# A change to a kernel

A Trainium2 kernel in raw Bass. Each change is traced through the code before it is run; then its result is given, and at the end why.

## The inputs

From the reference program:

~~~python
kernel_name = 'mk_early_fusion_d1_tok_img768_r4_543e65'
~~~

The reference program's inputs, by name, type and shape:

~~~text
x: float32 [32, 3, 224, 224]
txt: float32 [32, 77, 192]
L0_tok_w: float32 [192, 768]
L0_tok_b: float32 [192]
L0_tok_cls_token: float32 [1, 1, 192]
L0_tok_pos_embedding: float32 [1, 730, 192]
L0_attn_qkv_w: float32 [576, 192]
L0_attn_qkv_b: float32 [576]
L0_attn_qkv_B: float32 [576, 192]
L0_attn_proj_w: float32 [192, 192]
L0_attn_proj_b: float32 [192]
L0_attn_proj_B: float32 [192, 192]
L0_ffn_slot_params: float32 [192, 8, 4]
L0_ffn_scale: float32 []
L0_ffn_W_down: float32 [8, 192, 24]
L0_ffn_b_down: float32 [8, 24]
L0_ffn_W_up: float32 [8, 24, 192]
L0_ffn_b_up: float32 [8, 192]
~~~

## The kernel

This version passes the check below. Parts that the changes do not touch are left out, as marked.

~~~python
from contextlib import ExitStack
import concourse.bass as bass
from concourse import mybir
ALU = mybir.AluOpType
ACT = mybir.ActivationFunctionType
AX = mybir.AxisListType
F32 = mybir.dt.float32
BF16 = mybir.dt.bfloat16
C, IMG, P, S, D = 3, 224, 16, 8, 192
G = (IMG - P) // S + 1
BG = IMG // S
TXT = 77
NH, HD = 12, 16
NEXP, SLOTS, HID = 8, 4, 24
NS = NEXP * SLOTS
N = G * G + 1 + TXT
NT = 7
# ... lines 18 to 23 left out
NP = N + 1
HF = NP // 2
KB = 6
KR = KB * HD
KS = KR + 2
NG = NH // 4
UNITS = NG * NT
TILES = UNITS * 4
# ... lines 32 to 44 stand in the diff
    m_filled=86, m_drained=84, m_chain=2, shift_ready=1,
    c_filled=21, c_drained=21, c_chain=25, ln2_pool=8, x2_ready=1, disp_exp=1, comb_exp=1, diag_ready=1,
    hidden_ready=1, out_written=80,
)
def early_fusion(nc, B, t, scr_parts, scr_shift, out):
    with ExitStack() as ctx:
        def sb(name, shape, dt=F32):
            return ctx.enter_context(nc.sbuf_tensor(name, shape, dt))
        sem = {name: ctx.enter_context(nc.semaphore(name)) for name in PER}
        params_loaded = ctx.enter_context(nc.semaphore("params_loaded"))
# ... lines 55 to 77 left out
        held = sb("held", [1, 8])
# ... lines 79 to 87 left out
        f = sb("f", [96, 2, NP])
        r = sb("r", [96, 2, NP])
        parts = sb("parts", [96, 2, 3, NP], BF16)
# ... lines 91 to 96 stand in the diff
        probs = sb("probs", [TL, 2, 4, NP])
        den = sb("den", [128, NP])
        rec = sb("rec", [128, NP])
        oT = sb("oT", [128, NG, NP])
# ... lines 101 to 128 left out
        y = sb("y", [TL, NT, D])
        ps_s = ctx.enter_context(nc.psum_tensor("ps_s", [128, 2, 2, 512], F32))
# ... lines 131 to 144 stand in the diff
        quads = [(half, ts) for half in range(2) for ts in ((0, 1, 2, 3), (4, 5, 6))]
        block = ctx.enter_context(nc.Block())
        @block.sync
        def _(sp):
            load = lambda dst, src: sp.dma_start(dst, src).then_inc(params_loaded, 16)
            load(w_conv[:], t["w_conv"])
# ... lines 151 to 156 left out
            load(ident[:], t["ident"])
            load(w_p[:], t["w_p"])
            load(slots[:], t["slots"])
            load(scale_c[:], t["slot_scale"].partition_broadcast(96))
            load(w_down[:], t["w_down"])
            load(b_down[:], t["b_down"])
# ... lines 163 to 177 stand in the diff
                sp.dma_start(h[TGL + 1:TL, half, NT - 1, :], src[TX * (NT - 1):]).then_inc(sem["txt_loaded"], 16)
# ... lines 179 to 186 stand in the diff
                for first, dst, which in ((0, Qs, Q_PARTS), (2, Ks, K_PARTS)):
                    src = scr_parts[first:first + 2].rearrange("c (h d) s n -> d (c h) s n", d=HD)
                    for b, part in enumerate(which):
                        sp.dma_start(dst[HD * b:HD * b + HD, half], src[:, 4 * g:4 * g + 4, part])\
                            .then_inc(sem[signal], 16)
            def load_shift(g, half):
                sp.dma_start(Qs[KR:KS, half], scr_shift[:, 4 * g:4 * g + 4])\
                    .then_inc(sem[f"shift_loaded_{g}"], 16)
# ... lines 195 to 212 stand in the diff
                put(dst[0:1], y[TGL:TGL + 1, NT - 1])
# ... lines 214 to 216 left out
            sp.wait_ge(setup_done, 1)
            for half in range(2):
# ... lines 219 to 225 stand in the diff
                    load_txt(i + 1, 1 - parity)
# ... lines 227 to 246 stand in the diff
                step(2 * j + 1, True, True, True, 1)
# ... lines 248 to 252 left out
            sp.wait_ge(sem["out_written"], PER["out_written"] * B)
        @block.tensor
        def _(pe):
# ... lines 256 to 265 stand in the diff
                        o = bank[0:g * G, n * D:n * D + D]
                        for q, (dr, dc) in enumerate(((0, 0), (0, 1), (1, 0), (1, 1))):
                            last = mm(o, xa[:, dc, G * (r0 + dr):G * (r0 + dr + g)], w_conv[:, q],
                                      start=(q == 0), stop=False, skip_group_check=True)
                        for dr in range(2):
                            last = mm(o, xb[:, G * (r0 + dr):G * (r0 + dr + g)], w_conv[:, 4 + dr],
                                      start=False, stop=(dr == 1), skip_group_check=True)
# ... lines 273 to 279 stand in the diff
                                                   xn[0:rows(tile), tile, 96 * hf:96 * hf + 96],
                                                   ident[0:rows(tile), 0:rows(tile)])
                    last.then_inc(sem["a_filled"], 1)
                elif k < 16:
                    c, hf = divmod(k - 8, 2)
                    for kk in range(2):
# ... lines 286 to 293 stand in the diff
                                      w_v[0:kp, kk], start=(kk == 0), stop=(kk == 1), skip_group_check=True)
# ... lines 295 to 311 stand in the diff
                                                   x2[0:rows(tile), tile, 96 * hf:96 * hf + 96],
                                                   ident[0:rows(tile), 0:rows(tile)])
                elif k < 10:
                    hf = k - 8
                    for kk in range(2):
                        last = mm(bank[0:NS, 0:HF], slots[:, kk], x2T[:, kk, hf * HF:hf * HF + HF],
                                  start=(kk == 0), stop=(kk == 1))
                elif k == 10:
                    for tile in range(NT):
                        for kk in range(2):
# ... lines 322 to 333 stand in the diff
                elif k == 14:
                    for hf in range(2):
                        for tile in range(NT):
                            m = rows(tile)
                            last = mm(bank[0:96, hf * NS:hf * NS + NS], x2[0:m, tile, 96 * hf:96 * hf + 96],
                                      disp[0:m, tile], start=(tile == 0), stop=(tile == NT - 1), skip_group_check=True)
                elif k == 15:
                    for m in range(2):
                        for kk in range(2):
# ... lines 343 to 349 stand in the diff
                    for n, tile in enumerate(pairs[k - 17]):
                        last = mm(bank[0:TL, n * D:n * D + D], cT[:, TS * tile:TS * tile + TL], yt[:],
                                  start=True, stop=True, skip_group_check=True)
                last.then_inc(sem["c_filled"], 1)
            def scores(b, unit, heads, half):
# ... lines 355 to 364 stand in the diff
                    last.then_inc(sem["s_filled"], 1)
# ... lines 366 to 376 stand in the diff
                                  probs[0:m, (half + unit) % 2, j, hf * HF:hf * HF + HF],
# ... lines 378 to 402 stand in the diff
                    last.then_inc(sem["m_filled"], 1)
            def step(i, prep, att, fin, parity):
                if att:
                    scores(i, 0, range(4), parity)
                for s in range(UNITS):
                    if att and s + 1 < UNITS:
                        scores(i, s + 1, (0, 1), parity)
                    if fin and c_at[s]:
# ... lines 411 to 424 stand in the diff
            with pe.Fori(0, (B - 2) // 2) as j:
# ... lines 426 to 430 left out
        def _(act):
            def exps(b, unit, half):
                g, tile = divmod(unit, NT)
# ... lines 434 to 454 stand in the diff
            def step(i, prep, att, fin, parity):
                if att:
                    exps(i, 0, parity)
# ... lines 458 to 470 stand in the diff
            act.preload_act_table_set("natural_log_exp_and_others")
# ... lines 472 to 480 left out
        def _(dve):
# ... lines 482 to 490 left out
            V.memset(x2T[:, :, N:NP], 0.0)
            V.memset(Ks[KR:KS].rearrange("p a t d -> p (a t d)"), 1.0)
            V.memset(v[:, :, :, :, HD:HD + 1].rearrange("p a t g d -> p (a t g) d"), 1.0)
            V.memset(ps_o[:], 0.0)
            V.memset(neg[:], 0.0)
# ... lines 496 to 502 stand in the diff
            link(V.tensor_tensor(sq[:], slots[:], slots[:], ALU.mult))
            link(V.tensor_reduce(nrm[:], sq[:].rearrange("p k (e s) -> p k s e", e=NEXP), axis=AX.X, op=ALU.add))
# ... lines 505 to 507 left out
            link(V.tensor_scalar(nrm[:], nrm[:], scale_c[:], None, ALU.mult))
            for kk in range(2):
                last = V.tensor_tensor(slots[:, kk].rearrange("p (e s) -> p e s", e=NEXP),
                                       slots[:, kk].rearrange("p (e s) -> p e s", e=NEXP),
                                       nrm[:, kk].unsqueeze(1).to_broadcast([96, NEXP, SLOTS]), ALU.mult)
            last.then_inc(setup_done, 1)
# ... lines 514 to 524 stand in the diff
                    hf, tiles = quads[k - 4]
                    c0 = TS * tiles[0]
                    c1 = TS * tiles[-1] + rows(tiles[-1])
                    V.tensor_copy(xnT[0:96, hf, c0:c1], ps_a[0:96, 0:c1 - c0]).then_inc(sem["a_drained"], 1)
# ... lines 529 to 552 stand in the diff
                last.then_inc(sem[chain], 1)
            def normalise(dst, src, agg, factor, ready):
                for tile in range(NT):
                    last = V.tensor_scalar(dst[:, tile], src[:, tile], agg[:, tile, 0:1], factor[:, tile:tile + 1],
                                           ALU.subtract, ALU.mult)
                last.then_inc(sem[ready], 1)
# ... lines 559 to 589 stand in the diff
            step_count = [0]
# ... lines 591 to 599 stand in the diff
                    drained(V.tensor_tensor(h2[:, t0:t0 + n], ps_c[0:TL, 0:n * D].rearrange("p (t d) -> p t d", d=D),
                                            h[:, half, t0:t0 + n], ALU.add))
                elif k < 8:
                    hf, tiles = quads[k - 4]
                    c0 = TS * tiles[0]
                    c1 = TS * tiles[-1] + rows(tiles[-1])
                    drained(V.tensor_copy(x2T[:, hf, c0:c1], ps_c[0:96, 0:c1 - c0]))
                elif k < 10:
# ... lines 608 to 614 stand in the diff
                    chain(V.tensor_reduce(cmax[:], logits, axis=AX.X, op=ALU.max), c)
                    drained(V.tensor_tensor(lc[:], logits, cmax[:].unsqueeze(2).to_broadcast([TL, NT, NS]),
                                            ALU.subtract))
                elif k == 11:
                    drained(V.tensor_copy(disp[:].rearrange("p t s -> p (t s)"), ps_c[0:TL, 0:NT * NS]))
                elif k < 14:
# ... lines 621 to 624 left out
                elif k == 14:
                    drained(V.tensor_copy(xt[:].rearrange("p a s -> p (a s)"), ps_c[0:96, 0:2 * NS]))
# ... lines 627 to 648 stand in the diff
                chain(V.tensor_scalar(uc[:], u[:], 0.5 ** 0.5, ERF_MAX, ALU.mult, ALU.min), c)
                chain(V.tensor_scalar(uc[:], uc[:], -ERF_MAX, None, ALU.max), c)
                chain(V.tensor_tensor(u2[:], uc[:], uc[:], ALU.mult), c)
                chain(V.tensor_scalar(pn[:], u2[:], ERF_NUM[0], None, ALU.mult), c)
                for coef in ERF_NUM[1:-1]:
                    chain(V.scalar_tensor_tensor(pn[:], pn[:], coef, u2[:], ALU.add, ALU.mult), c)
# ... lines 655 to 659 left out
                chain(V.reciprocal(pd[:], pd[:]), c)
                chain(V.tensor_tensor(pn[:], pn[:], pd[:], ALU.mult), c)
                chain(V.scalar_tensor_tensor(pn[:], pn[:], 1.0, u[:], ALU.add, ALU.mult), c)
                V.scalar_tensor_tensor(hm[:], pn[:], 0.5, mask[:], ALU.mult, ALU.mult).then_inc(sem["hidden_ready"], 1)
            def step(i, prep, att, fin, parity):
                step_count[0] = 0
# ... lines 666 to 679 stand in the diff
                            carry(1)
                            for tile in range(NT):
                                last = V.bn_aggr(mv2[:, tile], st2[:, tile])
# ... lines 683 to 695 stand in the diff
                    if fin:
                        for k in c_at[s][1:]:
                            finish(i - 1, k, 1 - parity)
# ... lines 699 to 705 stand in the diff
                step(2 * j + 1, True, True, True, 1)
# ... lines 707 to 710 left out
        def _(pool):
            G_ = nc.gpsimd
            pool.wait_ge(setup_dve, 3)
# ... lines 714 to 722 stand in the diff
                    lambda: G_.tensor_tensor(ve2[:, 0:NT], mv2[:, :, 1], const[0:TL, 3, 0:NT], ALU.add),
                    lambda: G_.tensor_tensor(rstd2[:, 0:NT], ve2[:, 0:NT], const[0:TL, 0, 0:NT], ALU.pow),
                    lambda: G_.tensor_tensor(nr2[:, 0:NT], mv2[:, :, 1], const[0:TL, 5, 0:NT], ALU.mult),
                    lambda: G_.tensor_tensor(nr2[:, 0:NT], nr2[:, 0:NT], const[0:TL, 1, 0:NT], ALU.pow),
                    lambda: G_.tensor_tensor(nr2[:, 0:NT], nr2[:, 0:NT], rstd2[:, 0:NT], ALU.mult),
                    lambda: G_.tensor_tensor(nr2[:, 0:NT], nr2[:, 0:NT], const[0:TL, 4, 0:NT], ALU.add),
# ... lines 729 to 742 stand in the diff
                if fin:
                    layernorm2(i - 1)
                if prep:
# ... lines 746 to 755 left out
def kernel(**inputs):
    import numpy as np
# ... lines 758 to 764 stand in the diff
    w = inp["L0_tok_w"].reshape(D, C, 2, S, 2, S).transpose(2, 4, 1, 3, 5, 0).reshape(2, 2, C * S * S, D)
    w_conv = np.stack([w[0, 0, :128], w[0, 1, :128], w[1, 0, :128], w[1, 1, :128],
                       np.concatenate([w[0, 0, 128:], w[0, 1, 128:]]),
                       np.concatenate([w[1, 0, 128:], w[1, 1, 128:]])], axis=1)
# ... lines 769 to 782 left out
    arrays = {
# ... lines 784 to 786 left out
        "cls": np.concatenate([inp["L0_tok_cls_token"].reshape(1, 1, D), position[:1][None]], axis=1),
        "slots": halves(inp["L0_ffn_slot_params"].reshape(D, NS)),
        "slot_scale": inp["L0_ffn_scale"].reshape(1),
        "w_down": halves(inp["L0_ffn_W_down"].transpose(1, 0, 2).reshape(D, D)),
# ... lines 791 to 796 stand in the diff
    arrays = {f"in_{k}": np.ascontiguousarray(v) for k, v in arrays.items()}
    nc = bacc.Bacc("TRN2", target_bir_lowering=False, num_devices=1)
    nc.disable_value_cache = True
    t = {k[3:]: nc.dram_tensor(k, v.shape, mybir.dt.from_np(v.dtype), kind="ExternalInput").ap()
         for k, v in arrays.items()}
    scr_parts = nc.dram_tensor("scr_parts", [4, 96, 3, NP], BF16, kind="Internal").ap()
    scr_shift = nc.dram_tensor("scr_shift", [2, NH, NP], BF16, kind="Internal").ap()
# ... lines 804 to 807 left out
~~~

## The check

Each version is built for the chip and then run in the instruction-level simulator with its race detector on. The run must end, and the outputs must be finite and agree with the reference within bounds. A version can fail by a data race, a semaphore race, a deadlock, NaN or inf, wrong values, a read of memory that it has not written, or a refusal by the build. The simulator fills memory that was never written with NaN and refuses most reads of bytes that still belong to an earlier tile. The race detector takes semaphore waits and drains, with what follows from them, as order. Queue order serves between TensorE's matmuls and transposes, except in the row-tile case below; on another engine it does not order a compute instruction's write after an earlier compute instruction's read, whatever the distance. It also counts as data races, when nothing orders them, two engines on one PSUM bank and 32-partition quadrant, reads included; two matmuls from different row tiles of one tiling mode into one bank and quadrant; and two Pool instructions in which different Q7 cores both read or both write the same 16 partitions, the cores being counted from each operand's start partition. A wait on an engine's compute instruction covers its earlier compute instructions. Most reads of SBUF or PSUM bytes last written under another tensor's name are refused, padding included.

## Change 1, to the kernel above

~~~diff
--- before.py
+++ after.py
@@ -32,13 +32,14 @@
 Q_PARTS = (0, 0, 1, 1, 0, 2)
 K_PARTS = (0, 1, 0, 1, 2, 0)
 LN_EPS, L2_EPS = 1e-5, 1e-6
+LIMIT = 36.0
 ERF_NUM = (0.00022905065861350646, 0.0034082910107109506, 0.050955695062380861, 0.18520832239976145,
            1.128379143519084)
 ERF_DEN = (-1.1791602954361697e-7, 0.000023547966471313185, 0.0010179625278914885, 0.014070470171167667,
            0.11098505178285362, 0.49746925110067538, 1.0)
 ERF_MAX = 3.7439211627767994
 PER = dict(
-    x_loaded=48, txt_loaded=32, a_filled=20, a_drained=20, a_chain=2, ln1_pool=2, xn_ready=1,
+    x_loaded=48, txt_loaded=32, a_filled=21, a_drained=21, a_chain=2, bound_chain=3, flag_ready=1, flag_seen=3, ln1_pool=2, xn_ready=1,
     hi_ready=8, r_ready=8, mid_ready=4, parts_ready=4, parts_written_0=32, parts_written_1=32,
     group_loaded_0=192, group_loaded_1=192, group_loaded_2=192, m_loaded=384, shift_written=16,
     shift_loaded_0=16, shift_loaded_1=16, shift_loaded_2=16, s_filled=84, exp_done=84, pv_done=21, o_bcast=3, o_guess=6, o_chain=6, o_ready=3,
@@ -91,6 +92,11 @@
         Qs = sb("Qs", [KS, 2, 4, NP], BF16)
         Ks = sb("Ks", [KS, 2, 4, NP], BF16)
         v = sb("v", [TL, 2, NT, NH, HD + 1])
+        top = sb("top", [96, 4, 2])
+        bound = sb("bound", [96, 2])
+        most = sb("most", [1, 1])
+        flag = sb("flag", [1, 2], mybir.dt.int32)
+        head_rows = sb("head_rows_sb", [96, 6])
         mx = sb("mx", [TL, NT, NH])
         neg = sb("neg", [NH, NP])
         shift = sb("shift", [NH, 2, NP], BF16)
@@ -131,14 +137,14 @@
         ps_o = ctx.enter_context(nc.psum_tensor("ps_o", [128, 2, 512], F32))
         ps_a = ctx.enter_context(nc.psum_tensor("ps_a", [128, 512], F32))
         ps_c = ctx.enter_context(nc.psum_tensor("ps_c", [128, 512], F32))
-        def wait(eng, name, image, count):
+        def upto(name, image, count):
             value = image * PER[name] + count
-            if not isinstance(value, int) or value > 0:
-                eng.wait_ge(sem[name], value)
+            return max(value, 0) if isinstance(value, int) else value
         def rows(tile):
             return TL if tile == NT - 1 else TS
-        a_slot = [0, 1, 2, 3] + [5, 6, 7, 8] + list(range(9, 17)) + [17, 18, 19, 20]
-        a_at = {slot: k for k, slot in enumerate(a_slot)}
+        a_slot = [0, 1, 2, 3] + [5, 6, 7, 8] + list(range(9, 17)) + [17, 17, 18, 19, 20]
+        a_at = {slot: [k for k, at in enumerate(a_slot) if at == slot] for slot in range(UNITS)}
+        v_fill = {16: 0, 18: 1, 19: 2, 20: 3}
         c_slot = [0, 1, 2, 3] + [5, 6, 7, 8] + [9, 10, 10, 12, 12, 13, 14, 15, 16] + [17, 18, 19, 20]
         c_at = {slot: [k for k, at in enumerate(c_slot) if at == slot] for slot in range(UNITS)}
         pairs = [(0, 1), (2, 3), (4, 5), (6,)]
@@ -163,15 +169,16 @@
             load(w_up[:], t["w_up"])
             load(b_up[:], t["b_up"])
             load(mask[:], t["expert_mask"])
+            load(head_rows[:], t["head_rows"])
             def load_x(a):
-                wait(sp, "a_filled", a - 1, 4)
+                sp.wait_ge(sem["a_filled"], upto("a_filled", a - 1, 4))
                 src = t["x"][bass.ds(a, 1)].rearrange("a s p n -> p (a s) n")
                 sp.dma_start(xa[:], src[0:128]).then_inc(sem["x_loaded"], 16)
                 sp.dma_start(xb[0:64], src[128:192, 0]).then_inc(sem["x_loaded"], 16)
                 sp.dma_start(xb[64:128], src[128:192, 1]).then_inc(sem["x_loaded"], 16)
             def load_txt(a, half):
                 if not isinstance(a, int) or a >= 2:
-                    wait(sp, "c_drained", a - 2, 4)
+                    sp.wait_ge(sem["c_drained"], upto("c_drained", a - 2, 4))
                 src = t["txt"][bass.ds(a, 1)].rearrange("a n d -> (a n) d")
                 sp.dma_start(h[TG:TS, half, 0:NT - 1, :],
                              src[0:TX * (NT - 1)].rearrange("(t r) d -> r t d", r=TX)).then_inc(sem["txt_loaded"], 16)
@@ -179,8 +186,8 @@
             def write_parts(a):
                 for c in range(4):
                     if c == 0:
-                        wait(sp, "group_loaded_2", a, 0)
-                    wait(sp, "parts_ready", a, c + 1)
+                        sp.wait_ge(sem["group_loaded_2"], upto("group_loaded_2", a, 0))
+                    sp.wait_ge(sem["parts_ready"], upto("parts_ready", a, c + 1))
                     sp.dma_start(scr_parts[c], parts[:, c % 2])\
                         .then_inc(sem[f"parts_written_{c % 2}"], 16)
             def load_group(g, half, signal):
@@ -195,18 +202,18 @@
             def load_for_maxima(a, half):
                 for g in (1, 2):
                     if g == 1:
-                        wait(sp, "s_filled", a, 0)
+                        sp.wait_ge(sem["s_filled"], upto("s_filled", a, 0))
                     else:
-                        wait(sp, "m_filled", a, 56)
+                        sp.wait_ge(sem["m_filled"], upto("m_filled", a, 56))
                     load_group(g, half, "m_loaded")
             def send_shift(a, half):
-                wait(sp, "shift_ready", a, 1)
+                sp.wait_ge(sem["shift_ready"], upto("shift_ready", a, 1))
                 sp.dma_start(scr_shift.rearrange("s h n -> h s n"), shift[:]).then_inc(sem["shift_written"], 16)
-                wait(sp, "shift_written", a, 16)
+                sp.wait_ge(sem["shift_written"], upto("shift_written", a, 16))
                 load_shift(0, half)
             def store(c):
                 dst = out[bass.ds(c, 1)].rearrange("a n d -> (a n) d")
-                wait(sp, "c_drained", c, 21)
+                sp.wait_ge(sem["c_drained"], upto("c_drained", c, 21))
                 put = lambda d, s: sp.dma_start(d, s).then_inc(sem["out_written"], 16)
                 put(dst[1:1 + TG * (NT - 1)].rearrange("(t p) d -> p t d", p=TG), y[0:TG, 0:NT - 1])
                 put(dst[1 + TG * (NT - 1):1 + G * G], y[0:TGL, NT - 1])
@@ -219,7 +226,9 @@
                 sp.dma_start(h[TGL:TGL + 1, half, NT - 1, :], cls[0:1, 0, :]).then_inc(cls_placed, 16)
             def step(i, prep, att, fin, parity, ahead=True):
                 if att:
-                    wait(sp, "m_filled", i, 84)
+                    sp.wait_ge(sem["s_filled"], upto("s_filled", i, 0))
+                    sp.wait_ge(sem["m_filled"], upto("m_filled", i, 84))
+                    sp.wait_ge(sem["shift_written"], upto("shift_written", i, 16))
                     load_group(1, 1 - parity, "group_loaded_1")
                     load_shift(1, 1 - parity)
                 if prep:
@@ -227,20 +236,27 @@
                     if ahead:
                         load_x(i + 2)
                 if att:
-                    wait(sp, "s_filled", i, 28)
+                    sp.wait_ge(sem["s_filled"], upto("s_filled", i, 28))
                     load_group(2, parity, "group_loaded_2")
                     load_shift(2, parity)
                 if prep:
                     write_parts(i + 1)
-                    wait(sp, "s_filled", i, 56)
+                    sp.wait_ge(sem["s_filled"], upto("s_filled", i, 56))
                     for c in range(2):
-                        wait(sp, f"parts_written_{c}", i + 1, 32)
+                        sp.wait_ge(sem[f"parts_written_{c}"], upto(f"parts_written_{c}", i + 1, 32))
                     load_group(0, 1 - parity, "group_loaded_0")
+                if prep:
+                    sp.wait_ge(sem["flag_ready"], upto("flag_ready", i + 1, 1))
+                    sp.sem_inc(sem["flag_seen"], 1)
+                    with sp.If(sp.value_load(flag[0:1, 1 - parity:2 - parity]) > 0):
+                        load_for_maxima(i + 1, parity)
+                        send_shift(i + 1, 1 - parity)
+                    with sp.Else():
+                        sp.sem_inc(sem["m_loaded"], PER["m_loaded"])
+                        sp.dma_start(scr_shift, t["no_shift"]).then_inc(sem["shift_written"], 16)
+                        sp.dma_start(Qs[KR:KS, 1 - parity], t["no_shift"][:, 0:4]).then_inc(sem["shift_loaded_0"], 16)
                 if fin:
                     store(i - 1)
-                if prep:
-                    load_for_maxima(i + 1, parity)
-                    send_shift(i + 1, 1 - parity)
             step(-1, True, False, False, 1)
             step(0, True, True, False, 0)
             with sp.Fori(0, (B - 2) // 2 - 1) as j:
@@ -256,10 +272,10 @@
             mm = nc.tensor.matmul
             def prepare(a, k, half):
                 bank = ps_a
-                wait(pe, "a_drained", a, k)
+                pe.wait_ge(sem["a_drained"], upto("a_drained", a, k))
                 if k < 4:
                     if k == 0:
-                        wait(pe, "x_loaded", a, 48)
+                        pe.wait_ge(sem["x_loaded"], upto("x_loaded", a, 48))
                     for n, tile in enumerate(pairs[k]):
                         g = 3 if tile == NT - 1 else GR
                         r0 = GR * tile
@@ -273,7 +289,7 @@
                     last.then_inc(sem["a_filled"], 1)
                 elif k < 8:
                     if k == 4:
-                        wait(pe, "xn_ready", a, 1)
+                        pe.wait_ge(sem["xn_ready"], upto("xn_ready", a, 1))
                     hf, tiles = quads[k - 4]
                     for n, tile in enumerate(tiles):
                         last = nc.tensor.transpose(bank[0:96, n * TS:n * TS + rows(tile)],
@@ -286,8 +302,14 @@
                         last = mm(bank[0:96, 0:HF], w_qk[:, kk, 96 * c:96 * c + 96], xnT[0:96, kk, hf * HF:hf * HF + HF],
                                   start=(kk == 0), stop=(kk == 1))
                     last.then_inc(sem["a_filled"], 1)
+                elif k == 17:
+                    pe.wait_ge(sem["bound_chain"], upto("bound_chain", a, 3))
+                    for c in range(2):
+                        last = mm(bank[0:1, 6 * c:6 * c + 6], bound[:, c:c + 1], head_rows[:], start=True, stop=True,
+                                  skip_group_check=True)
+                    last.then_inc(sem["a_filled"], 1)
                 else:
-                    for n, tile in enumerate(pairs[k - 16]):
+                    for n, tile in enumerate(pairs[v_fill[k]]):
                         for kk in range(2):
                             kp = 96 + kk
                             last = mm(bank[0:TL, n * D:n * D + D], xnT[0:kp, kk, TS * tile:TS * tile + TL],
@@ -295,17 +317,17 @@
                     last.then_inc(sem["a_filled"], 1)
             def finish(c, k):
                 bank = ps_c
-                wait(pe, "c_drained", c, k)
+                pe.wait_ge(sem["c_drained"], upto("c_drained", c, k))
                 if k < 4:
                     if k == 0:
-                        wait(pe, "o_ready", c, 3)
+                        pe.wait_ge(sem["o_ready"], upto("o_ready", c, 3))
                     for n, tile in enumerate(pairs[k]):
                         for g in range(NG):
                             last = mm(bank[0:TL, n * D:n * D + D], oT[:, g, TS * tile:TS * tile + TL], w_p[:, g],
                                       start=(g == 0), stop=(g == NG - 1), skip_group_check=True)
                 elif k < 8:
                     if k == 4:
-                        wait(pe, "x2_ready", c, 1)
+                        pe.wait_ge(sem["x2_ready"], upto("x2_ready", c, 1))
                     hf, tiles = quads[k - 4]
                     for n, tile in enumerate(tiles):
                         last = nc.tensor.transpose(bank[0:96, n * TS:n * TS + rows(tile)],
@@ -322,12 +344,12 @@
                             last = mm(bank[0:TL, tile * NS:tile * NS + NS], x2T[:, kk, TS * tile:TS * tile + TL],
                                       slots[:, kk], start=(kk == 0), stop=(kk == 1), skip_group_check=True)
                 elif k == 11:
-                    wait(pe, "diag_ready", c, 1)
+                    pe.wait_ge(sem["diag_ready"], upto("diag_ready", c, 1))
                     for tile in range(NT):
                         last = mm(bank[0:TL, tile * NS:tile * NS + NS], lT[:, TS * tile:TS * tile + TL], diag[:],
                                   start=True, stop=True, skip_group_check=True)
                 elif k < 14:
-                    wait(pe, "comb_exp", c, 1)
+                    pe.wait_ge(sem["comb_exp"], upto("comb_exp", c, 1))
                     for n, tile in enumerate(quads[k - 12][1]):
                         last = nc.tensor.transpose(bank[0:NS, n * TS:n * TS + rows(tile)], lc[0:rows(tile), tile],
                                                    ident[0:rows(tile), 0:rows(tile)])
@@ -343,7 +365,7 @@
                             last = mm(bank[0:96, m * NS:m * NS + NS], w_down[:, kk, 96 * m:96 * m + 96], xt[:, kk],
                                       start=(kk == 0), stop=(kk == 1), skip_group_check=True)
                 elif k == 16:
-                    wait(pe, "hidden_ready", c, 1)
+                    pe.wait_ge(sem["hidden_ready"], upto("hidden_ready", c, 1))
                     for m in range(2):
                         last = mm(bank[0:NS, 0:D], hm[:, m], w_up[:, m], start=(m == 0), stop=(m == 1))
                 else:
@@ -355,10 +377,10 @@
                 g, tile = divmod(unit, NT)
                 for j in heads:
                     n = 4 * unit + j
-                    wait(pe, "exp_done", b, n - 1)
+                    pe.wait_ge(sem["exp_done"], upto("exp_done", b, n - 1))
                     if tile == 0 and j == 0:
-                        wait(pe, f"group_loaded_{g}", b, 192)
-                        wait(pe, f"shift_loaded_{g}", b, 16)
+                        pe.wait_ge(sem[f"group_loaded_{g}"], upto(f"group_loaded_{g}", b, 192))
+                        pe.wait_ge(sem[f"shift_loaded_{g}"], upto(f"shift_loaded_{g}", b, 16))
                     for hf in range(2):
                         last = mm(ps_s[0:rows(tile), n % 2, hf, 0:HF], Ks[:, (half + g) % 2, j, TS * tile:TS * tile + rows(tile)],
                                   Qs[:, (half + g) % 2, j, hf * HF:hf * HF + HF], start=True, stop=True)
@@ -366,11 +388,11 @@
             def weigh(b, unit, half):
                 g, tile = divmod(unit, NT)
                 m = rows(tile)
-                wait(pe, "exp_done", b, 4 * unit + 4)
+                pe.wait_ge(sem["exp_done"], upto("exp_done", b, 4 * unit + 4))
                 if unit == 0:
-                    wait(pe, "a_drained", b, 20)
+                    pe.wait_ge(sem["a_drained"], upto("a_drained", b, 21))
                 if tile == 0:
-                    wait(pe, "o_ready", b, g)
+                    pe.wait_ge(sem["o_ready"], upto("o_ready", b, g))
                 for hf in range(2):
                     for j in range(4):
                         last = mm(ps_o[32 * j:32 * j + HD + 1, hf, 0:HF], v[0:m, half, tile, 4 * g + j],
@@ -378,25 +400,25 @@
                                   start=(tile == 0), stop=(tile == NT - 1), tile_position=(0, 32 * j))
                 last.then_inc(sem["pv_done"], 1)
             def maxima(a, half):
-                wait(pe, "group_loaded_0", a, 192)
+                pe.wait_ge(sem["group_loaded_0"], upto("group_loaded_0", a, 192))
                 for head in range(NH):
                     g, j = divmod(head, 4)
                     if j == 0 and g:
-                        wait(pe, "m_loaded", a, 192 * g)
+                        pe.wait_ge(sem["m_loaded"], upto("m_loaded", a, 192 * g))
                     at = half if g == 0 else 1 - half
                     for tile in range(NT):
                         n = head * NT + tile
                         if n >= 2:
-                            wait(pe, "m_drained", a, n - 1)
+                            pe.wait_ge(sem["m_drained"], upto("m_drained", a, n - 1))
                         else:
-                            wait(pe, "exp_done", a - 1, 84)
+                            pe.wait_ge(sem["exp_done"], upto("exp_done", a - 1, 84))
                         for hf in range(2):
                             lo = hf * (HF - 1)
                             last = mm(ps_s[0:TL, n % 2, hf, 0:HF], Qs[0:KR, at, j, TS * tile:TS * tile + TL],
                                       Ks[0:KR, at, j, lo:lo + HF], start=True, stop=True)
                         last.then_inc(sem["m_filled"], 1)
                 for n, tiles in enumerate(((0, 1, 2, 3), (4, 5, 6))):
-                    wait(pe, "m_drained", a, 84)
+                    pe.wait_ge(sem["m_drained"], upto("m_drained", a, 84))
                     for q, tile in enumerate(tiles):
                         last = nc.tensor.transpose(ps_s[0:NH, 0, n, q * TS:q * TS + rows(tile)],
                                                    mx[0:rows(tile), tile], ident[0:rows(tile), 0:rows(tile)])
@@ -411,14 +433,20 @@
                         finish(i - 1, c_at[s][0])
                     if att and s + 1 < UNITS:
                         scores(i, s + 1, (2, 3), parity)
-                    if prep and s in a_at:
-                        prepare(i + 1, a_at[s], 1 - parity)
+                    if prep:
+                        for k in a_at[s]:
+                            prepare(i + 1, k, 1 - parity)
                     if att:
                         weigh(i, s, parity)
                     if fin and len(c_at[s]) > 1:
                         finish(i - 1, c_at[s][1])
                 if prep:
-                    maxima(i + 1, 1 - parity)
+                    pe.wait_ge(sem["flag_ready"], upto("flag_ready", i + 1, 1))
+                    pe.sem_inc(sem["flag_seen"], 1)
+                    with pe.If(pe.value_load(flag[0:1, 1 - parity:2 - parity]) > 0):
+                        maxima(i + 1, 1 - parity)
+                    with pe.Else():
+                        pe.sem_inc(sem["m_filled"], PER["m_filled"])
             pe.wait_ge(setup_done, 1)
             step(-1, True, False, False, 1)
             step(0, True, True, False, 0)
@@ -434,21 +462,21 @@
                 m = rows(tile)
                 for j in range(4):
                     n = 4 * unit + j
-                    wait(act, "s_filled", b, n + 1)
+                    act.wait_ge(sem["s_filled"], upto("s_filled", b, n + 1))
                     if j == 0:
-                        wait(act, "pv_done", b, unit - 1)
+                        act.wait_ge(sem["pv_done"], upto("pv_done", b, unit - 1))
                     nc.scalar.activation(probs[0:m, (half + unit) % 2, j].rearrange("p (a n) -> p a n", a=2),
                                          ps_s[0:m, n % 2, :, 0:HF], ACT.Exp).then_inc(sem["exp_done"], 1)
             def guess(b, g):
-                wait(act, "o_bcast", b, g + 1)
+                act.wait_ge(sem["o_bcast"], upto("o_bcast", b, g + 1))
                 nc.scalar.activation(rec[:], den[:], ACT.Ln).then_inc(sem["o_guess"], 1)
-                wait(act, "o_guess", b, 2 * g + 1)
+                act.wait_ge(sem["o_guess"], upto("o_guess", b, 2 * g + 1))
                 nc.scalar.activation(rec[:], rec[:], ACT.Exp, scale=-1.0).then_inc(sem["o_guess"], 1)
             def copy_qk(a, k):
                 c, hf = divmod(k - 8, 2)
-                wait(act, "a_filled", a, k + 1)
+                act.wait_ge(sem["a_filled"], upto("a_filled", a, k + 1))
                 if hf == 0:
-                    wait(act, "r_ready", a, 2 * (c - 1))
+                    act.wait_ge(sem["r_ready"], upto("r_ready", a, 2 * (c - 1)))
                 nc.scalar.activation(f[:, c % 2, hf * HF:hf * HF + HF], ps_a[0:96, 0:HF], ACT.Identity,
                                      bias=b_qk[:, c:c + 1], scale=HD ** -0.5 if c < 2 else 1.0)\
                     .then_inc(sem["a_drained"], 1)
@@ -458,13 +486,13 @@
                 for s in range(UNITS):
                     if att and s + 1 < UNITS:
                         exps(i, s + 1, parity)
-                    if prep and 8 <= a_at.get(s, 0) < 16:
-                        copy_qk(i + 1, a_at[s])
+                    if prep and 9 <= s < 17:
+                        copy_qk(i + 1, a_at[s][0])
                     if fin and s == 10:
-                        wait(act, "c_chain", i - 1, 3)
+                        act.wait_ge(sem["c_chain"], upto("c_chain", i - 1, 3))
                         nc.scalar.activation(lT[:, 0:N], lT[:, 0:N], ACT.Exp, bias=nmax[:], accum_out=dsum[:])\
                             .then_inc(sem["disp_exp"], 1)
-                        wait(act, "c_drained", i - 1, 11)
+                        act.wait_ge(sem["c_drained"], upto("c_drained", i - 1, 11))
                         nc.scalar.activation(lc[:], lc[:], ACT.Exp).then_inc(sem["comb_exp"], 1)
                     if att and s % NT == NT - 1:
                         guess(i, s // NT)
@@ -496,7 +524,7 @@
             for n, value in enumerate((-0.5, 0.5, -1.0, LN_EPS, L2_EPS, float(D), 0.0)):
                 last = V.memset(const[:, n], value)
             link(last)
-            dve.wait_ge(params_loaded, 16 * 16)
+            dve.wait_ge(params_loaded, 17 * 16)
             V.tensor_tensor(pos[:], pos[:], tokb[:].unsqueeze(1).to_broadcast([TG, NT, D]), ALU.add)
             V.tensor_tensor(cls[:, 0], cls[:, 0], cls[:, 1], ALU.add)
             V.tensor_scalar(b_qk[:, 0:2], b_qk[:, 0:2], HD ** -0.5, None, ALU.mult)
@@ -514,11 +542,11 @@
             dve.wait_ge(cls_placed, 32)
             def prepare(a, k, half):
                 if not 8 <= k < 16:
-                    wait(dve, "a_filled", a, k + 1)
+                    dve.wait_ge(sem["a_filled"], upto("a_filled", a, k + 1))
                 if k < 4:
                     n, t0 = len(pairs[k]), pairs[k][0]
                     m = TG if n == 2 else TGL
-                    wait(dve, "c_drained", a - 2, k + 1)
+                    dve.wait_ge(sem["c_drained"], upto("c_drained", a - 2, k + 1))
                     V.tensor_tensor(h[0:m, half, t0:t0 + n], ps_a[0:m, 0:n * D].rearrange("p (t d) -> p t d", d=D),
                                     pos[0:m, t0:t0 + n], ALU.add).then_inc(sem["a_drained"], 1)
                 elif k < 8:
@@ -529,24 +557,38 @@
                 elif k < 16:
                     c, hf = divmod(k - 8, 2)
                     cols = slice(hf * HF, hf * HF + HF)
-                    wait(dve, "a_drained", a, k + 1)
-                    wait(dve, f"parts_written_{c % 2}", a, 16 * (c // 2))
+                    dve.wait_ge(sem["a_drained"], upto("a_drained", a, k + 1))
+                    dve.wait_ge(sem[f"parts_written_{c % 2}"], upto(f"parts_written_{c % 2}", a, 16 * (c // 2)))
                     V.tensor_copy(parts[:, c % 2, 0, cols], f[:, c % 2, cols]).then_inc(sem["hi_ready"], 1)
-                    wait(dve, "hi_ready", a, k - 7)
+                    V.tensor_reduce(top[:, c, hf:hf + 1], f[:, c % 2, cols], axis=AX.X, op=ALU.max,
+                                    apply_absolute_value=True)
+                    dve.wait_ge(sem["hi_ready"], upto("hi_ready", a, k - 7))
                     V.tensor_tensor(r[:, c % 2, cols], f[:, c % 2, cols], parts[:, c % 2, 0, cols], ALU.subtract)\
                         .then_inc(sem["r_ready"], 1)
+                elif k == 17:
+                    V.tensor_reduce(most[:], ps_a[0:1, 0:12], axis=AX.X, op=ALU.max).then_inc(sem["a_drained"], 1)
+                    dve.wait_ge(sem["a_drained"], upto("a_drained", a, 18))
+                    dve.wait_ge(sem["flag_seen"], upto("flag_seen", a - 1, 0))
+                    V.tensor_scalar(flag[0:1, half:half + 1], most[:], LIMIT, None, ALU.is_gt)\
+                        .then_inc(sem["flag_ready"], 1)
                 else:
-                    n, t0 = len(pairs[k - 16]), pairs[k - 16][0]
+                    n, t0 = len(pairs[v_fill[k]]), pairs[v_fill[k]][0]
                     V.tensor_copy(v[:, half, t0:t0 + n, :, 0:HD],
                                   ps_a[0:TL, 0:n * D].rearrange("p (t g d) -> p t g d", g=NH, d=HD))\
                         .then_inc(sem["a_drained"], 1)
+            def bounds(a):
+                V.memset(held[:, 3:4], 0.0).then_inc(sem["bound_chain"], 1)
+                dve.wait_ge(sem["bound_chain"], upto("bound_chain", a, 1))
+                V.tensor_tensor(top[:, :, 0], top[:, :, 0], top[:, :, 1], ALU.max).then_inc(sem["bound_chain"], 1)
+                dve.wait_ge(sem["bound_chain"], upto("bound_chain", a, 2))
+                V.tensor_tensor(bound[:], top[:, 0:2, 0], top[:, 2:4, 0], ALU.mult).then_inc(sem["bound_chain"], 1)
             def carry(n):
                 V.memset(held[:, n:n + 1], 0.0)
             def stats(src, into, agg, chain, image):
                 for tile in range(NT):
                     last = V.bn_stats(into[:, tile], src[:, tile])
                 last.then_inc(sem[chain], 1)
-                wait(dve, chain, image, 1)
+                dve.wait_ge(sem[chain], upto(chain, image, 1))
                 carry(0)
                 for tile in range(NT):
                     last = V.bn_aggr(agg[:, tile], into[:, tile])
@@ -559,31 +601,31 @@
             def maxima(a):
                 for n in range(TILES):
                     head, tile = divmod(n, NT)
-                    wait(dve, "m_filled", a, n + 1)
+                    dve.wait_ge(sem["m_filled"], upto("m_filled", a, n + 1))
                     V.tensor_reduce(mx[:, tile, head:head + 1], ps_s[0:TL, n % 2, :, 0:HF], axis=AX.XY, op=ALU.max)\
                         .then_inc(sem["m_drained"], 1)
-                wait(dve, "shift_written", a, 0)
-                wait(dve, "m_filled", a, 86)
+                dve.wait_ge(sem["shift_written"], upto("shift_written", a, 0))
+                dve.wait_ge(sem["m_filled"], upto("m_filled", a, 86))
                 V.tensor_scalar(neg[:, 0:4 * TS], ps_s[0:NH, 0, 0, 0:4 * TS], -1.0, None, ALU.mult)
                 V.tensor_scalar(neg[:, 4 * TS:N], ps_s[0:NH, 0, 1, 0:N - 4 * TS], -1.0, None, ALU.mult)\
                     .then_inc(sem["m_chain"], 1)
-                wait(dve, "m_chain", a, 1)
+                dve.wait_ge(sem["m_chain"], upto("m_chain", a, 1))
                 V.tensor_copy(shift[:, 0], neg[:]).then_inc(sem["m_chain"], 1)
-                wait(dve, "m_chain", a, 2)
+                dve.wait_ge(sem["m_chain"], upto("m_chain", a, 2))
                 V.tensor_tensor(shift[:, 1], neg[:], shift[:, 0], ALU.subtract).then_inc(sem["shift_ready"], 1)
             def divide(b, g):
-                wait(dve, "pv_done", b, NT * (g + 1))
-                wait(dve, "c_filled", b - 1, 4)
-                wait(dve, "o_ready", b, g)
+                dve.wait_ge(sem["pv_done"], upto("pv_done", b, NT * (g + 1)))
+                dve.wait_ge(sem["c_filled"], upto("c_filled", b - 1, 4))
+                dve.wait_ge(sem["o_ready"], upto("o_ready", b, g))
                 carry(2)
                 V.stream_shuffle(den[:].rearrange("p (a n) -> p a n", a=2), ps_o[:, :, 0:HF], [HD] * 32)\
                     .then_inc(sem["o_bcast"], 1)
-                wait(dve, "o_guess", b, 2 * g + 2)
+                dve.wait_ge(sem["o_guess"], upto("o_guess", b, 2 * g + 2))
                 V.tensor_tensor(den[:], den[:], rec[:], ALU.mult).then_inc(sem["o_chain"], 1)
-                wait(dve, "o_chain", b, 2 * g + 1)
+                dve.wait_ge(sem["o_chain"], upto("o_chain", b, 2 * g + 1))
                 V.scalar_tensor_tensor(den[:], den[:], 2.0, rec[:], ALU.subtract, ALU.mult)\
                     .then_inc(sem["o_chain"], 1)
-                wait(dve, "o_chain", b, 2 * g + 2)
+                dve.wait_ge(sem["o_chain"], upto("o_chain", b, 2 * g + 2))
                 V.scalar_tensor_tensor(oT[:, g].rearrange("p (a n) -> p a n", a=2), ps_o[:, :, 0:HF], -1.0,
                                        den[:].rearrange("p (a n) -> p a n", a=2), ALU.mult, ALU.mult)\
                     .then_inc(sem["o_ready"], 1)
@@ -591,9 +633,9 @@
             def chain(ins, c):
                 step_count[0] += 1
                 ins.then_inc(sem["c_chain"], 1)
-                wait(dve, "c_chain", c, step_count[0])
+                dve.wait_ge(sem["c_chain"], upto("c_chain", c, step_count[0]))
             def finish(c, k, half):
-                wait(dve, "c_filled", c, k + 1)
+                dve.wait_ge(sem["c_filled"], upto("c_filled", c, k + 1))
                 drained = lambda ins: ins.then_inc(sem["c_drained"], 1)
                 if k < 4:
                     n, t0 = len(pairs[k]), pairs[k][0]
@@ -608,7 +650,7 @@
                     c0, c1 = (0, HF) if k == 8 else (HF, N)
                     drained(V.tensor_copy(lT[:, c0:c1], ps_c[0:NS, 0:c1 - c0]))
                     if k == 9:
-                        wait(dve, "c_drained", c, 10)
+                        dve.wait_ge(sem["c_drained"], upto("c_drained", c, 10))
                         chain(V.tensor_reduce(nmax[:], lT[:, 0:N], axis=AX.X, op=ALU.max, negate=True), c)
                 elif k == 10:
                     logits = ps_c[0:TL, 0:NT * NS].rearrange("p (t s) -> p t s", s=NS)
@@ -627,22 +669,22 @@
                 elif k == 15:
                     drained(V.tensor_tensor(u[:], ps_c[0:96, 0:2 * NS].rearrange("p (a s) -> p a s", s=NS),
                                             b_down[:].unsqueeze(2).to_broadcast([96, 2, NS]), ALU.add))
-                    wait(dve, "c_drained", c, 16)
+                    dve.wait_ge(sem["c_drained"], upto("c_drained", c, 16))
                     gelu(c)
                 elif k == 16:
                     drained(V.tensor_tensor(yt[:], ps_c[0:NS, 0:D], b_up[:], ALU.add))
                 else:
                     if k == 17:
-                        wait(dve, "out_written", c, 0)
+                        dve.wait_ge(sem["out_written"], upto("out_written", c, 0))
                     for n, tile in enumerate(pairs[k - 17]):
                         last = V.scalar_tensor_tensor(y[:, tile], ps_c[0:TL, n * D:n * D + D], crec[:, tile:tile + 1],
                                                       h2[:, tile], ALU.mult, ALU.add)
                     drained(last)
             def weights(c):
-                wait(dve, "disp_exp", c, 1)
+                dve.wait_ge(sem["disp_exp"], upto("disp_exp", c, 1))
                 chain(V.reciprocal(drec[:], dsum[:]), c)
                 V.tensor_scalar(diag[:], ident[0:NS, 0:NS], drec[:], None, ALU.mult).then_inc(sem["diag_ready"], 1)
-                wait(dve, "comb_exp", c, 1)
+                dve.wait_ge(sem["comb_exp"], upto("comb_exp", c, 1))
                 chain(V.tensor_reduce(csum[:], lc[:], axis=AX.X, op=ALU.add), c)
                 chain(V.reciprocal(crec[:], csum[:]), c)
             def gelu(c):
@@ -666,14 +708,14 @@
                 for s in range(UNITS):
                     if fin:
                         if s == 4:
-                            wait(dve, "ln2_pool", i - 1, 8)
+                            dve.wait_ge(sem["ln2_pool"], upto("ln2_pool", i - 1, 8))
                             normalise(x2, h2, mv2, sc2, "x2_ready")
                         if s == 11:
                             weights(i - 1)
                         for k in c_at[s][:1]:
                             finish(i - 1, k, 1 - parity)
                         if s == 3:
-                            wait(dve, "c_drained", i - 1, 4)
+                            dve.wait_ge(sem["c_drained"], upto("c_drained", i - 1, 4))
                             for tile in range(NT):
                                 last = V.bn_stats(st2[:, tile], h2[:, tile])
                             chain(last, i - 1)
@@ -683,13 +725,15 @@
                             chain(last, i - 1)
                     if prep:
                         if s == 4:
-                            wait(dve, "ln1_pool", i + 1, 2)
+                            dve.wait_ge(sem["ln1_pool"], upto("ln1_pool", i + 1, 2))
                             normalise(xn, h[:, 1 - parity], mv, rstd, "xn_ready")
-                        if s in a_at:
-                            prepare(i + 1, a_at[s], 1 - parity)
+                        for k in a_at[s]:
+                            prepare(i + 1, k, 1 - parity)
+                        if s == 16:
+                            bounds(i + 1)
                         if s == 3:
-                            wait(dve, "a_drained", i + 1, 4)
-                            wait(dve, "txt_loaded", i + 1, 32)
+                            dve.wait_ge(sem["a_drained"], upto("a_drained", i + 1, 4))
+                            dve.wait_ge(sem["txt_loaded"], upto("txt_loaded", i + 1, 32))
                             stats(h[:, 1 - parity], st, mv, "a_chain", i + 1)
                     if att and s % NT == NT - 1:
                         divide(i, s // NT)
@@ -699,7 +743,14 @@
                 if fin:
                     assert step_count[0] == PER["c_chain"], step_count
                 if prep:
-                    maxima(i + 1)
+                    dve.wait_ge(sem["flag_ready"], upto("flag_ready", i + 1, 1))
+                    dve.sem_inc(sem["flag_seen"], 1)
+                    with dve.If(dve.value_load(flag[0:1, 1 - parity:2 - parity]) > 0):
+                        maxima(i + 1)
+                    with dve.Else():
+                        dve.sem_inc(sem["m_drained"], PER["m_drained"])
+                        dve.sem_inc(sem["m_chain"], PER["m_chain"])
+                        dve.sem_inc(sem["shift_ready"], PER["shift_ready"])
             step(-1, True, False, False, 1)
             step(0, True, True, False, 0)
             with dve.Fori(0, (B - 2) // 2) as j:
@@ -714,9 +765,9 @@
             G_.tensor_tensor(nrm[:].rearrange("p a s -> p (a s)"), nrm[:].rearrange("p a s -> p (a s)"),
                              const[0:96, 1, 0:2 * SLOTS], ALU.pow).then_inc(setup_pool, 1)
             def layernorm1(a):
-                wait(pool, "a_chain", a, 2)
+                pool.wait_ge(sem["a_chain"], upto("a_chain", a, 2))
                 G_.tensor_tensor(ve[:, 0:NT], mv[:, :, 1], const[0:TL, 3, 0:NT], ALU.add).then_inc(sem["ln1_pool"], 1)
-                wait(pool, "ln1_pool", a, 1)
+                pool.wait_ge(sem["ln1_pool"], upto("ln1_pool", a, 1))
                 G_.tensor_tensor(rstd[:, 0:NT], ve[:, 0:NT], const[0:TL, 0, 0:NT], ALU.pow).then_inc(sem["ln1_pool"], 1)
             def layernorm2(c):
                 ops = [
@@ -729,14 +780,14 @@
                     lambda: G_.tensor_tensor(nr2[:, 0:NT], nr2[:, 0:NT], const[0:TL, 2, 0:NT], ALU.pow),
                     lambda: G_.tensor_tensor(sc2[:, 0:NT], rstd2[:, 0:NT], nr2[:, 0:NT], ALU.mult),
                 ]
-                wait(pool, "c_chain", c, 2)
+                pool.wait_ge(sem["c_chain"], upto("c_chain", c, 2))
                 for n, op in enumerate(ops):
-                    wait(pool, "ln2_pool", c, n)
+                    pool.wait_ge(sem["ln2_pool"], upto("ln2_pool", c, n))
                     op().then_inc(sem["ln2_pool"], 1)
             def split(a, c):
-                wait(pool, "r_ready", a, 2 * c + 2)
+                pool.wait_ge(sem["r_ready"], upto("r_ready", a, 2 * c + 2))
                 G_.tensor_tensor(parts[:, c % 2, 1], r[:, c % 2], const[0:96, 6, 0:1].to_broadcast([96, NP]), ALU.add).then_inc(sem["mid_ready"], 1)
-                wait(pool, "mid_ready", a, c + 1)
+                pool.wait_ge(sem["mid_ready"], upto("mid_ready", a, c + 1))
                 G_.tensor_tensor(parts[:, c % 2, 2], r[:, c % 2], parts[:, c % 2, 1], ALU.subtract)\
                     .then_inc(sem["parts_ready"], 1)
             def step(i, prep, att, fin, parity):
@@ -758,7 +809,7 @@
     import concourse.bacc as bacc
     from concourse.bass_utils import run_bass_kernel_spmd
     inp = {k: np.asarray(v) for k, v in inputs.items()}
-    f32 = np.float32
+    f32, bf16 = np.float32, mybir.dt.np(BF16)
     B = inp["x"].shape[0]
     blocks = inp["x"].reshape(B, C, BG, S, BG, S).transpose(0, 1, 3, 5, 2, 4).reshape(B, C * S * S, BG, BG)
     x = np.stack([blocks[..., :G], blocks[..., 1:]], axis=1).reshape(B, 2, C * S * S, BG * G)
@@ -791,6 +842,7 @@
         "b_down": inp["L0_ffn_b_down"].reshape(2, 96).T,
         "w_up": halves(inp["L0_ffn_W_up"].reshape(D, D)),
         "b_up": np.repeat(inp["L0_ffn_b_up"], SLOTS, axis=0),
+        "head_rows": np.repeat(np.eye(6, dtype=f32), HD, axis=0), "no_shift": np.zeros((2, NH, NP), bf16),
         "ident": np.eye(128, dtype=f32),
         "expert_mask": halves((expert[:, None] == np.arange(NS)[None] // SLOTS).astype(f32)),
     }
~~~

### Trace

1. Hunks in order.
- Constants: `LIMIT`; `PER` gains `bound_chain=3, flag_ready=1, flag_seen=3`; `a_filled`/`a_drained` go 20 to 21.
- Tensors `top`, `bound`, `most`, `flag` (int32, two columns), `head_rows`.
- `wait` becomes `upto`, with integers clamped at 0; slot 17 holds k=16 and 17; `v_fill`.
- SP: load of `head_rows`; two more waits before group 1; the maxima block moves before `store` and becomes If/Else with `no_shift`.
- PE: fill 17 into `ps_a`, `weigh` waits 21, conditional `maxima`.
- ACT: `a_at[s][0]` for slots 9 to 16.
- DVE: absolute-value reduction, `bounds`, flag computation, conditional `maxima`, parameter wait 17*16.
- Pool: wait spelling only. Host: `head_rows`, `no_shift`.

2. Numbering. `a_slot` gives k 0..3 at slots 0..3, 4..7 at 5..8, 8..15 at 9..16, 16 and 17 at 17, and 18, 19, 20 at 18, 19, 20. `v_fill` maps 16, 18, 19, 20 to pairs 0..3, so all seven v tiles are produced. Each k increments `a_filled` once and `a_drained` once: 21. ACT takes k=8..15, matching DVE's exclusion. The clamped waits at 0 pass immediately, as skipping them did. Closed.

3. Can slot 17 deadlock? DVE runs k=15 and `bounds` at s=16. PE's k=17 waits `a_drained` 21a+17, met by DVE's k=16, and `bound_chain` 3a+3. Before k=16 DVE finishes c-fill 17, which PE issued earlier at s=17. DVE's k=17 then waits `a_filled` 21a+18. No cycle.

4. New operands. `head_rows` is [96,6], loaded under its own name; the DVE wait at 272 covers 17 loads and PE waits `setup_done`. The matmul has lhsT [96,1] and rhs [96,6] with output [1,6], in columns 0..5 and 6..11 of one bank. The second `start=True` clears bits, not data, as the Trainium skill's PSUM page states, and neither group accumulates further. DVE reads exactly those 12 columns. Added space is about 76 bytes per partition before padding; the total cannot be formed from the printed tensors.

5. Does anything overwrite `f` before the new reduction reads it? The reduction stands between the `hi_ready` copy and the `r_ready` subtraction. ACT's next write of that `f` slot waits `r_ready` for the earlier channel (c=2 waits 8a+2), which covers earlier DVE instructions. Closed.

6. `top` read after write: `bounds` issues a memset with `bound_chain` 3a+1 and waits on it. That completion covers the eight reductions. The in-place max increments to 3a+2, waited before the product; the product gives 3a+3, which PE waits. For the next image, DVE has waited `a_filled` 21a+18, behind PE's wait on the product, so rewriting `top` is ordered. `bound` is free because PE's read finished before that same `a_filled`. `most` is waited through `a_drained` 21a+18. The `held[:, 3:4]` column is distinct from the printed `carry` columns 0, 1, 2.

7. Flag reuse: the increment of `flag_seen` precedes the `value_load`. Can image a overwrite the flag of a-2 before it is read?
- PE: its load for a-2 precedes the matmul whose `a_filled` 21a+18 DVE waits.
- SP: its load for a-2 happens in step a-3. In step a-2 it issues `load_x(a)`; PE waits `x_loaded` before a's fills. DVE also waits `txt_loaded` for a at s=3.
- DVE: its own load precedes drains that PE waits before those fills.
So the reads are ordered without leaning on `flag_seen`.

8. Can different `flag_seen` increments meet 3(a-1)? Image a-1's increments need `flag_ready` a, which follows DVE's `txt_loaded` wait for a-1, issued by SP after its increment for a-2. PE and DVE increment in program order. At the wait all 3a increments are already ordered, and image a's cannot come before its `flag_ready`. For a=0 and a=1 the value is 0. Closed.

9. Branch totals. If: `m_filled` 84+2=86, `m_drained` 84, `m_chain` 2, `shift_ready` 1, `m_loaded` 2*192=384, `shift_written` 16, `shift_loaded_0` 16. Else adds the same by `PER` and two DMAs. All three engines read the same flag column: at step -1, parity 1, column 0; at step 0, column 1; DVE writes `half = 1 - parity`. They therefore agree.

10. In Else PE's `sem_inc` on `m_filled` is a sequencer increment, and the Trainium skill's PSUM page warns that such an increment does not show earlier matmuls complete. Does SP then overwrite Qs/Ks too soon? `load_group(1, 1 - parity)` now first waits `s_filled` 84i, carried by the last score matmul of image i-1, whose groups 0 and 2 read that half. In the If case `m_filled` 86i+84 covers maxima matmuls. In Else no maxima matmul exists. Closed.

11. Is the `scr_shift` overwrite in Else ordered after `load_shift(1)` and `load_shift(2)` of image i? PE waits `shift_loaded_2` for unit 14, issued at s=13, and `shift_loaded_1` at s=6. Flag fill 17 comes at s=17, and SP waits its `flag_ready`. Both reads have landed. Its next reader, `load_shift(1)`, follows the added `shift_written` 16i+16 wait. That is the order the DMA page demands, since one queue does not order dependent DMAs.

12. The Else DMA into `Qs[KR:KS, 1 - parity]`: group 1 of image i used that half and SP waited `s_filled` 84i+56. PE waits `shift_loaded_0` before unit 0. Shapes are [2,4,NP] on both sides, both bf16; `scr_shift` and `no_shift` are [2,12,808]. Closed.

13. Which orders vanish with `maxima`? In `ps_s`, score n=0 waits `exp_done` 84b-1, covering n=82, the last in that slot; n=1 waits 84b. `ps_o` waits `o_ready` 3b. `probs` for unit 0 waits `pv_done` 21b-1, covering unit 19, which held that slot. DVE's `h2` rewrite waits `c_filled`, behind PE's `o_ready` 3, and `divide` at s=20 follows finish 20. `scr_parts` overwrites wait `parts_ready`, later than PE's waits for groups 0 and 1, and SP's own `group_loaded_2` wait covers group 2. An If after an Else resumes at exact totals.

14. Does moving `store` after the branch block progress? PE and DVE reach maxima after c-fills through 20; DVE's k=17 of finish needs only `out_written` of earlier images. SP's wait `m_filled` 86a+56 needs no store. No cycle.

15. Values: `top` holds per-channel maxima of |q| scaled and |k|; the product summed over 16 channels bounds each head's logit, padding column included. Below 36, exp stays between about 2e-16 and 4e15, sums near 3e18 are within fp32, and the reciprocal guess by Ln/Exp keeps its Newton correction. An unshifted softmax equals the shifted one. With a larger bound the former path runs.

16. No fault was found. The riskiest new access is the Else write of `scr_shift`, closed by `flag_ready` behind PE's `shift_loaded_2` wait, with its read closed by the added `shift_written` wait. What remains is builder acceptance of `apply_absolute_value`, `value_load` and large `sem_inc`, which no printed line refutes. The forecast is a pass.

Verdict before the run: it passes the check (chance of passing: 80 in 100).

### Result

The version passed the check.

## Why change 1 passed

A near version failed with a data race:

~~~text
RaceCondition: Single-core race (core 0)
WRITE(f) without proper synchronization with prior op READ(f) which is DVE instruction #61, but this WRITE is only synchronized with DVE instructions through #60.
Prior Instruction I-12002 : DVE TensorReduce out=[dt.float32@top_set+1:[[8, 96], [1, 1]]] in=[dt.float32@f_set+404:[[1616, 96], [1, 404]]] op=AluOpType.max axis=AxisListType.X apply_absolute_value=True 
Current Instruction I-9028 : ACT Activation wait:S[a_filled]>=14 out=[dt.float32@f_set+404:[[1616, 96], [1, 404]]] in=[dt.float32@ps_a_set:[[512, 96], [1, 404]], dt.float32@b_qk_sb_set+2:[[4, 96], [1, 1]], 1, 0] func=ActivationFunctionType.Identity  update:S[a_drained]++1
~~~

From that version to this one:

~~~diff
--- before.py
+++ after.py
@@ -561,9 +561,9 @@
                     dve.wait_ge(sem[f"parts_written_{c % 2}"], upto(f"parts_written_{c % 2}", a, 16 * (c // 2)))
                     V.tensor_copy(parts[:, c % 2, 0, cols], f[:, c % 2, cols]).then_inc(sem["hi_ready"], 1)
+                    V.tensor_reduce(top[:, c, hf:hf + 1], f[:, c % 2, cols], axis=AX.X, op=ALU.max,
+                                    apply_absolute_value=True)
                     dve.wait_ge(sem["hi_ready"], upto("hi_ready", a, k - 7))
                     V.tensor_tensor(r[:, c % 2, cols], f[:, c % 2, cols], parts[:, c % 2, 0, cols], ALU.subtract)\
                         .then_inc(sem["r_ready"], 1)
-                    V.tensor_reduce(top[:, c, hf:hf + 1], f[:, c % 2, cols], axis=AX.X, op=ALU.max,
-                                    apply_absolute_value=True)
                 elif k == 17:
                     V.tensor_reduce(most[:], ps_a[0:1, 0:12], axis=AX.X, op=ALU.max).then_inc(sem["a_drained"], 1)
~~~

The riskiest spot is the added reading of `f`. The DVE's `V.tensor_reduce(top[:, c, hf:hf + 1], f[:, c % 2, cols], ...)` reads a slot that ACT reuses two channels later. ACT's guard on that reuse is `act.wait_ge(sem["r_ready"], upto("r_ready", a, 2 * (c - 1)))`, taken at `hf == 0`. For c=2 it is 8a+2, which the c=0, hf=1 subtraction reaches.

In this version the reduction is issued before that subtraction. By the check's rule, a wait on an engine's compute instruction covers its earlier compute instructions, so `r_ready` covers the reduction too.

The near version issued the reduction after the subtraction. Its message names I-12002, which reads `f_set+404` into `top_set+1`: c=0, hf=1. The racing write is I-9028 with `S[a_filled]>=14`: k=13, c=2, hf=1, into the same `f_set+404`. It is ordered only through DVE #60 while the read is #61. From the code, #60 is likely the subtraction. The `a_filled` wait does not help: PE's fill 13 waits `a_drained`, which ACT increments for k=12, not the DVE. The ordering rule comes from the check and the `#60`/`#61` wording from the message. The architecture page also says that the engines run in parallel and synchronise only through semaphores.

The trace in hindsight. The forecast was right. Step 5 decided it: it placed the reduction "between the `hi_ready` copy and the `r_ready` subtraction" and tied ACT's reuse to 8a+2, exactly what the near version lost. The pass settles step 16's doubt for this build: `apply_absolute_value`, `value_load` and the large `sem_inc` counts were accepted. It shows no fault in the orders of steps 7, 8, 10 and 11 on the paths that ran. Which branch the test inputs took is not printed, so the result alone does not confirm the `maxima` path for a bound above `LIMIT`. Behaviour on a chip is not run.

To carry over. When a second compute reader of a reused buffer is added on an engine, check that it is issued before the compute instruction whose semaphore the next writer waits on, not merely near it, or that another wait or a drain orders it before that writer.
